# Earlier overflow-sweep decision from per-row span maxima, chunk spans computed only inside the sweep, last part of the sums clear moved to GpSimd, window starts loaded at each step

A Trainium2 kernel in raw Bass, reviewed for correctness before it was run.

## The reference

~~~python
import numpy as np
import jax
import jax.numpy as jnp
def _softmax(x, axis=-1):
    return jax.nn.softmax(x, axis=axis)
def _gelu(x):
    return jax.nn.gelu(x, approximate=True)
def _silu(x):
    return jax.nn.silu(x)
def _sigmoid(x):
    return jax.nn.sigmoid(x)
def _layernorm(x, axis=-1, eps=1e-05):
    m = jnp.mean(x, axis=axis, keepdims=True)
    v = jnp.var(x, axis=axis, keepdims=True)
    return (x - m) / jnp.sqrt(v + eps)
def _scatter_add(tgt, idx, src, axis=0):
    return tgt.at[idx].add(src)
def _segment_sum(src, seg, n):
    return jax.ops.segment_sum(src, seg, n)
kernel_name = 'mk_gnn_resnorm_d1_gnn_r8_6d634c'
def setup_inputs(seed: int=0):
    np.random.seed(seed)
    _w = jnp.asarray
    def _rec_inputs():
        import jax
        import jax.numpy as jnp
        _gk = jax.random.key(seed)
        x = -0.000202 + 1 * jax.random.normal(jax.random.fold_in(_gk, 1), (12500, 64), jnp.float32)
        src = jax.random.randint(jax.random.fold_in(_gk, 2), (400000,), 0, 12500, jnp.int32)
        dst = jnp.minimum((12500 * jax.random.uniform(jax.random.fold_in(_gk, 3), (400000,)) ** 2.0).astype(jnp.int32), 99999)
        _o = jnp.argsort(dst, stable=True)
        src = src[_o]
        dst = dst[_o]
        edge_attr_64 = -8.47137e-05 + 0.99988 * jax.random.normal(jax.random.fold_in(_gk, 11), (400000, 64), jnp.float32)
        return (x, src, dst, edge_attr_64)
    x, src, dst, edge_attr_64 = _rec_inputs()
    def _L0_gnn_setup():
        import jax, jax.numpy as jnp
        import numpy as np
        D = 64
        N_ATOMS = 12500
        N_BONDS = 187500
        def _gated_mlp(x, W1, b1, W2, b2, G1, g1, G2, g2):
            h = jax.nn.silu(x @ W1 + b1)
            h = jax.nn.silu(h @ W2 + b2)
            g = jax.nn.silu(x @ G1 + g1)
            g = jax.nn.sigmoid(g @ G2 + g2)
            return h * g
        key = jax.random.key(seed)
        ks = jax.random.split(key, 8)
        s = 1.0 / np.sqrt(D)
        return {'atom_features': jax.random.normal(ks[0], (N_ATOMS, D), jnp.float32), 'bond_features': jax.random.normal(ks[1], (N_BONDS, D), jnp.float32), 'W1': jax.random.normal(ks[2], (D, D), jnp.float32) * s, 'b1': jnp.zeros((D,), jnp.float32), 'W2': jax.random.normal(ks[3], (D, D), jnp.float32) * s, 'b2': jnp.zeros((D,), jnp.float32), 'G1': jax.random.normal(ks[4], (D, D), jnp.float32) * s, 'g1': jnp.zeros((D,), jnp.float32), 'G2': jax.random.normal(ks[5], (D, D), jnp.float32) * s, 'g2': jnp.zeros((D,), jnp.float32), 'bond_atom_indices': jax.random.randint(ks[6], (N_BONDS, 2), 0, N_ATOMS, jnp.int32)}
    _L0_gnn_all = _L0_gnn_setup()
    _L0_gnn_in = {k: v for k, v in _L0_gnn_all.items() if k in ('W1', 'b1', 'W2', 'b2', 'G1', 'g1', 'G2', 'g2')}
    del _L0_gnn_all
    return {'x': x, 'src': src, 'dst': dst, 'edge_attr_64': edge_attr_64, 'L0_gnn_W1': _L0_gnn_in['W1'], 'L0_gnn_b1': _L0_gnn_in['b1'], 'L0_gnn_W2': _L0_gnn_in['W2'], 'L0_gnn_b2': _L0_gnn_in['b2'], 'L0_gnn_G1': _L0_gnn_in['G1'], 'L0_gnn_g1': _L0_gnn_in['g1'], 'L0_gnn_G2': _L0_gnn_in['G2'], 'L0_gnn_g2': _L0_gnn_in['g2']}
def reference(x, src, dst, edge_attr_64, L0_gnn_W1, L0_gnn_b1, L0_gnn_W2, L0_gnn_b2, L0_gnn_G1, L0_gnn_g1, L0_gnn_G2, L0_gnn_g2):
    import jax
    import jax.numpy as jnp
    def _L0_gnn_ref(atom_features, bond_features, W1, b1, W2, b2, G1, g1, G2, g2, bond_atom_indices):
        import jax, jax.numpy as jnp
        import numpy as np
        D = 64
        N_ATOMS = 12500
        N_BONDS = 187500
        def _gated_mlp(x, W1, b1, W2, b2, G1, g1, G2, g2):
            h = jax.nn.silu(x @ W1 + b1)
            h = jax.nn.silu(h @ W2 + b2)
            g = jax.nn.silu(x @ G1 + g1)
            g = jax.nn.sigmoid(g @ G2 + g2)
            return h * g
        messages = _gated_mlp(bond_features, W1, b1, W2, b2, G1, g1, G2, g2)
        recv = bond_atom_indices[:, 1]
        summed = jax.ops.segment_sum(messages, recv, num_segments=atom_features.shape[0])
        return atom_features + summed
    edge_index_t = jnp.stack([src, dst], axis=1)
    x = _layernorm(x + _L0_gnn_ref(x, edge_attr_64, L0_gnn_W1, L0_gnn_b1, L0_gnn_W2, L0_gnn_b2, L0_gnn_G1, L0_gnn_g1, L0_gnn_G2, L0_gnn_g2, edge_index_t), axis=-1)
    return x
_drawn_inputs = setup_inputs
def setup_inputs(seed=0):
    import zlib
    import numpy as np
    out = dict(_drawn_inputs(seed))
    spreads = {'L0_gnn_b1': (0.0, 0.1),
     'L0_gnn_b2': (0.0, 0.1),
     'L0_gnn_g1': (0.0, 0.327),
     'L0_gnn_g2': (0.0, 0.1)}
    factors = {}
    for name, (base, spread) in spreads.items():
        noise = np.random.default_rng([zlib.crc32(name.encode()), seed]).standard_normal(out[name].shape)
        drawn = base * np.exp(spread * noise) if base else spread * noise
        out[name] = jnp.asarray(drawn.astype(out[name].dtype))
    for name, factor in factors.items():
        out[name] = (out[name] * factor).astype(out[name].dtype)
    return out
~~~

## The kernel before

This version passed the check below.

~~~python
import numpy as np
import concourse.bass as bass
from concourse import mybir
from contextlib import ExitStack
P = 128
D = 64
NODES = 12500
EDGES = 400000
TILE = 128
TILES = 4
HALF = TILE * TILES
CHUNK = 2 * HALF
BODY = 4
CHUNKS = -(-EDGES // (CHUNK * BODY)) * BODY
HALVES = 2 * CHUNKS
HALF_ROWS = 112
HALF_COLS = HALVES // HALF_ROWS
DST_PARTS = slice(0, HALF_COLS // 2), slice(HALF_COLS // 2, HALF_COLS)
WINDOW = 48
BLOCKS = -(-NODES // P)
NODES_PAD = BLOCKS * P
SUM_COLS = -(-NODES_PAD // WINDOW) * WINDOW
HEAD = 2 * BODY
LEAD = 3
SLOTS = 4
NODE_LOADS = 7
SCALE = D // 2
ZEROS = SUM_COLS // 4, SUM_COLS * 5 // 6
WINDOWS = SUM_COLS // WINDOW
LAST_BASE = SUM_COLS - WINDOW
FINAL = 7
FINALS = BLOCKS // FINAL
FOLD = D + D // 2
EPS = 1e-5
assert (FINAL + 1) * D <= HALF
assert HALF_ROWS * HALF_COLS == HALVES and FINALS * FINAL == BLOCKS and CHUNKS % BODY == 0
assert BLOCKS == CHUNKS // BODY
def build(nc, x_nodes, x_edges, dst_halves, dst_tiles, first_weights, second_weights, b_first, b_second, out):
    fp32, fp32r, bf16, i32 = mybir.dt.float32, mybir.dt.float32r, mybir.dt.bfloat16, mybir.dt.int32
    ALU, ACT, AX = mybir.AluOpType, mybir.ActivationFunctionType, mybir.AxisListType
    def exists(c):
        return not isinstance(c, int) or 0 <= c < CHUNKS
    def wait(eng, sem, value):
        if not isinstance(value, int) or value > 0:
            eng.wait_ge(sem, value)
    def pipeline(eng, step):
        for s in range(-LEAD, BODY):
            step(0, s)
        with eng.Fori(1, CHUNKS // BODY - 1) as j:
            for s in range(BODY):
                step(j, s)
        for s in range(BODY + LEAD):
            step(CHUNKS // BODY - 1, s)
    with ExitStack() as ctx:
        def sb(name, shape, dt=fp32):
            return ctx.enter_context(nc.sbuf_tensor(name, shape, dt))
        def ps(name, shape):
            return ctx.enter_context(nc.psum_tensor(name, shape, fp32))
        def sem(name):
            return ctx.enter_context(nc.semaphore(name))
        w1g1 = sb("w1g1", [P, P])
        w1g1_high = sb("w1g1_high", [P, P], fp32r)
        w1g1_low = sb("w1g1_low", [P, P], fp32r)
        w2g2 = sb("w2g2", [P, P])
        b1g1 = sb("b1g1", [P, 1])
        bias_in = sb("bias_in", [P, P])
        bias_rest = sb("bias_rest", [P, 2, P])
        bias_rows = sb("bias_rows", [P, P], bf16)
        bias_ones = sb("bias_ones", [P, P], bf16)
        iota = sb("iota", [P, WINDOW])
        fold = sb("fold", [P, FOLD])
        x_in = [sb(f"x_in{s}", [P, HALF]) for s in range(SLOTS)]
        x_parts = [sb(f"x_parts{s}", [P, 2, HALF], fp32r) for s in range(2)]
        hidden = [sb(f"hidden{s}", [P, 2, HALF]) for s in range(2)]
        silu = [sb(f"silu{s}", [P, 2 * TILES, D]) for s in range(2)]
        gate = [sb(f"gate{s}", [P, 2 * TILES, D]) for s in range(2)]
        msg = [sb(f"msg{s}", [P, 2 * TILES, 2, D]) for s in range(2)]
        msg_low = [sb(f"msg_low{s}", [P, 2 * TILES, 2, D], bf16) for s in range(2)]
        onehot = [sb(f"onehot{s}", [P, 2 * TILES, WINDOW], bf16) for s in range(2)]
        dst_head = sb("dst_head", [HEAD, HALF], i32)
        head_least = sb("head_least", [HEAD, 2])
        head_base = sb("head_base", [HEAD, 1], i32)
        dst_h = sb("dst_h", [HALF_ROWS, HALF_COLS, HALF], i32)
        ends = sb("ends", [HALF_ROWS, 3, HALF_COLS])
        base_span = sb("base_span", [HALF_ROWS, 2, HALF_COLS], i32)
        dst_t = sb("dst_t", [P, HALVES, TILES], i32)
        base = sb("base", [P, HALVES], i32)
        span = sb("span", [1, HALVES], i32)
        chunk_span = sb("chunk_span", [1, CHUNKS], i32)
        most_span = sb("most_span", [1, 1], i32)
        rel = sb("rel", [P, HALVES, TILES])
        target = sb("target", [P, 2, TILES])
        sums = sb("sums", [P, SUM_COLS])
        x_n = sb("x_n", [P, BLOCKS, D])
        x_sum = sb("x_sum", [P, BLOCKS])
        sq = [sb(f"sq{s}", [P, FINAL, D]) for s in range(2)]
        stat = sb("stat", [P, 4, BLOCKS])
        warm = sb("warm", [1, 1])
        p_first = [ps(f"p_first{s}", [P, 2, HALF]) for s in range(2)]
        p_second = ps("p_second", [P, 2 * TILES, 2, D])
        p_seg = [ps(f"p_seg{s}", [P, 512]) for s in range(2)]
        scratch = nc.dram_tensor("base_span_scratch", (2, HALF_ROWS, HALF_COLS), i32, kind="Internal").ap()
        head_scratch = nc.dram_tensor("head_scratch", (HEAD, 1), i32, kind="Internal").ap()
        w1_in, w2_in, b1_in, b2_in = sem("w1_in"), sem("w2_in"), sem("b1_in"), sem("b2_in")
        x_loaded = [sem(f"x_loaded{s}") for s in range(SLOTS)]
        dst_h_in, dst_t_in = [sem(f"dst_h_in{k}") for k in range(2)], [sem(f"dst_t_in{k}") for k in range(2)]
        base_out, base_in = sem("base_out"), sem("base_in")
        head_in, head_step, head_ready = sem("head_in"), sem("head_step"), sem("head_ready")
        head_out, head_base_in = sem("head_out"), sem("head_base_in")
        span_ready, span_out, span_in = sem("span_ready"), sem("span_out"), sem("span_in")
        x_n_in, x_summed, x_centred = sem("x_n_in"), sem("x_summed"), sem("x_centred")
        consts, weights_split = sem("consts"), sem("weights_split")
        bias_ones_ready, bias_step = sem("bias_ones_ready"), sem("bias_step")
        msg_low_zero, sums_zero = sem("msg_low_zero"), sem("sums_zero")
        ends_step, base_ready, rel_ready = sem("ends_step"), sem("base_ready"), sem("rel_ready")
        greatest, spans_ready = sem("greatest"), sem("spans_ready")
        high_ready, parts_ready = sem("high_ready"), sem("parts_ready")
        first_done, hidden_ready = sem("first_done"), sem("hidden_ready")
        second_done, silu_ready, gate_ready = sem("second_done"), sem("silu_ready"), sem("gate_ready")
        onehot_ready, msg_ready = sem("onehot_ready"), sem("msg_ready")
        rest_ready, low_ready = sem("rest_ready"), sem("low_ready")
        seg_done, sums_added = sem("seg_done"), sem("sums_added")
        w_x, w_high, w_parts, w_first = sem("sweep_x"), sem("sweep_high"), sem("sweep_parts"), sem("sweep_first")
        w_hidden, w_second, w_silu, w_gate = sem("sweep_hidden"), sem("sweep_second"), sem("sweep_silu"), sem("sweep_gate")
        w_msg, w_rest, w_low = sem("sweep_msg"), sem("sweep_rest"), sem("sweep_low")
        w_target, w_onehot, w_seg, w_added = sem("sweep_target"), sem("sweep_onehot"), sem("sweep_seg"), sem("sweep_added")
        swept = sem("swept")
        fold_done, y_ready = sem("fold_done"), sem("y_ready")
        squared, summed, var_ready, std_ready = sem("squared"), sem("summed"), sem("var_ready"), sem("std_ready")
        rstd_ready, normed, last_normed = sem("rstd_ready"), sem("normed"), sem("last_normed")
        stored = sem("stored")
        def folded(f):
            return p_first[f // 2 % 2][:, f % 2, :]
        def sweep(eng, chunk_work, sems, before=None, after=None, settle=None):
            eng.wait_ge(spans_ready, 3)
            most = eng.value_load(most_span[0:1, 0:1])
            with eng.If(most > WINDOW - 1):
                if before:
                    before()
                with eng.Fori(0, CHUNKS) as c:
                    wide = eng.value_load(chunk_span[0:1, bass.ds(c, 1)])
                    with eng.If(wide > WINDOW - 1):
                        chunk_work(c)
                    with eng.Else():
                        settle(c) if settle else eng.drain()
                        for sem, by in sems:
                            eng.sem_inc(sem, by)
                if after:
                    after()
        def norm(eng, f, normed):
            cols = slice(f * FINAL, (f + 1) * FINAL)
            eng.wait_ge(rstd_ready, f + 1)
            eng.tensor_tensor(x_n[:, cols, :], x_n[:, cols, :],
                              stat[:, 3, cols].rearrange("p (b o) -> p b o", o=1).broadcast_to([P, FINAL, D]),
                              ALU.mult).then_inc(normed, 1)
        block = ctx.enter_context(nc.Block())
        @block.sync
        def _(sp):
            def load_x(j, s):
                sp.dma_start(x_in[s][:, :], x_edges[:, bass.ds(j * SLOTS + s, 1), :].rearrange("p a n -> p (a n)"))\
                  .then_inc(x_loaded[s], 16)
            def load_dst_h(k):
                part = DST_PARTS[k]
                sp.dma_start(dst_h[:, part, :], dst_halves[:, part, :]).then_inc(dst_h_in[k], 16)
            def load_dst_t(k):
                part = slice(0, HEAD) if k == 0 else slice(HEAD, HALVES)
                sp.dma_start(dst_t[:, part, :], dst_tiles[:, part, :]).then_inc(dst_t_in[k], 16)
            def load_nodes(n):
                part = slice(BLOCKS * n // NODE_LOADS, BLOCKS * (n + 1) // NODE_LOADS)
                sp.dma_start(x_n[:, part, :], x_nodes[:, part, :]).then_inc(x_n_in, 16)
            load_x(0, 0)
            load_x(0, 1)
            sp.dma_start(dst_head[:, :], dst_halves.rearrange("r c n -> (r c) n")[0:HEAD]).then_inc(head_in, 16)
            sp.dma_start(b1g1[:, :], b_first).then_inc(b1_in, 16)
            load_dst_h(0)
            load_x(0, 2)
            load_dst_h(1)
            load_x(0, 3)
            load_dst_t(0)
            sp.wait_ge(head_ready, 1)
            sp.dma_start(head_scratch, head_base[:, :]).then_inc(head_out, 16)
            sp.wait_ge(parts_ready, 2)
            load_x(1, 0)
            sp.wait_ge(head_out, 16)
            sp.dma_start(base[:, 0:HEAD], head_scratch.rearrange("h o -> (h o)").partition_broadcast(P))\
              .then_inc(head_base_in, 16)
            sp.wait_ge(parts_ready, 4)
            load_x(1, 1)
            sp.wait_ge(base_ready, 1)
            sp.dma_start(scratch[0], base_span[:, 0, :]).then_inc(base_out, 16)
            sp.wait_ge(parts_ready, 6)
            load_x(1, 2)
            sp.wait_ge(base_out, 16)
            sp.dma_start(base[:, HEAD:], scratch[0].rearrange("r h -> (r h)")[HEAD:].partition_broadcast(P))\
              .then_inc(base_in, 16)
            sp.wait_ge(parts_ready, 8)
            load_x(1, 3)
            load_dst_t(1)
            for s in range(SLOTS):
                sp.wait_ge(parts_ready, (s + 1 + SLOTS) * 2)
                load_x(2, s)
                for n in range(NODE_LOADS * s // SLOTS, NODE_LOADS * (s + 1) // SLOTS):
                    load_nodes(n)
            with sp.Fori(3, CHUNKS // SLOTS) as j:
                for s in range(SLOTS):
                    sp.wait_ge(parts_ready, (j * SLOTS + (s + 1 - SLOTS)) * 2)
                    load_x(j, s)
            def chunk_work(c):
                sp.wait_ge(w_added, c * WINDOWS + 1)
                sp.dma_start(x_in[0][:, :], x_edges[:, bass.ds(c, 1), :].rearrange("p a n -> p (a n)"))\
                  .then_inc(w_x, 16)
            def before():
                sp.wait_ge(sums_added, HALVES)
                sp.sem_inc(w_x, 16)
            sp.wait_ge(span_ready, 1)
            sp.dma_start(scratch[1], base_span[:, 1, :]).then_inc(span_out, 16)
            sp.wait_ge(span_out, 16)
            sp.dma_start(span[:, :], scratch[1:2].rearrange("k r h -> k (r h)")).then_inc(span_in, 16)
            sweep(sp, chunk_work, [(w_x, 16)], before, settle=lambda c: sp.wait_ge(w_x, c * 16 + 16))
            for f in range(FINALS):
                if f < FINALS - 1:
                    sp.wait_ge(normed, f + 1)
                else:
                    sp.wait_ge(last_normed, 1)
                sp.dma_start(out[:, f * FINAL:(f + 1) * FINAL, :], x_n[:, f * FINAL:(f + 1) * FINAL, :])\
                  .then_inc(stored, 16)
            sp.wait_ge(stored, 16 * FINALS)
        @block.gpsimd
        def _(pool):
            pool.memset(bias_ones[:, :], 0.0).then_inc(bias_ones_ready, 1)
            for k in range(3):
                pool.wait_ge(bias_ones_ready, k + 1)
                pool.memset(bias_ones[32 * k:32 * k + 1, :], 1.0).then_inc(bias_ones_ready, 1)
            pool.wait_ge(bias_ones_ready, 4)
            for s in range(2):
                pool.memset(msg_low[s][:, :, 1, :], 0.0).then_inc(msg_low_zero, 1)
            pool.memset(sums[:, 0:ZEROS[0]], 0.0).then_inc(sums_zero, 1)
            pool.wait_ge(b2_in, 16)
            pool.wait_ge(msg_low_zero, 2)
            pool.tensor_copy(bias_rows[:, :], bias_in[:, :]).then_inc(bias_step, 1)
            pool.wait_ge(bias_step, 1)
            pool.tensor_tensor(bias_rest[:, 0, :], bias_in[:, :], bias_rows[:, :], ALU.subtract).then_inc(bias_step, 1)
            pool.wait_ge(bias_step, 2)
            for k, rows in enumerate((slice(32, 64), slice(64, P))):
                pool.tensor_copy(bias_rows[rows, :], bias_rest[rows, 0, :]).then_inc(bias_step, 1)
                pool.wait_ge(bias_step, 3 + k)
            pool.tensor_tensor(bias_rest[64:P, 1, :], bias_rest[64:P, 0, :], bias_rows[64:P, :], ALU.subtract)\
                .then_inc(bias_step, 1)
            pool.wait_ge(bias_step, 5)
            pool.tensor_copy(bias_rows[64:P, :], bias_rest[64:P, 1, :]).then_inc(bias_step, 1)
            pool.wait_ge(bias_step, 6)
            pool.iota(iota[:, :], [[1, WINDOW]], base=0, channel_multiplier=0,
                      allow_small_or_imprecise_dtypes=True).then_inc(consts, 1)
            pool.memset(fold[:, 0:D], -SCALE / 2 / D).then_inc(consts, 1)
            pool.memset(fold[:, D:], 0.0).then_inc(consts, 1)
            pool.wait_ge(consts, 3)
            for h in range(2):
                pool.affine_select(out=fold[:, 0:D], in_=fold[:, 0:D], compare_op=ALU.not_equal, fill=SCALE / 2 * (1 - 1 / D),
                                   base=-D * h, pattern=[[-1, D]], channel_multiplier=1).then_inc(consts, 1)
                pool.wait_ge(consts, 4 + h)
            pool.memset(sums[:, ZEROS[0]:ZEROS[1]], 0.0).then_inc(sums_zero, 1)
            def upper(ap):
                return ap.bitcast(bf16).rearrange("p t (d two) -> p t d two", two=2)[:, :, :, 1]
            def split(c, s, msg_ready, rest_ready, low_ready):
                pool.wait_ge(msg_ready, c + 1)
                whole, rest = msg[s % 2][:, :, 0, :], msg[s % 2][:, :, 1, :]
                pool.tensor_tensor(rest, whole, upper(whole), ALU.subtract).then_inc(rest_ready, 1)
                pool.wait_ge(rest_ready, c + 1)
                pool.tensor_tensor(msg_low[s % 2][:, :, 0, :], rest, upper(rest), ALU.subtract)\
                    .then_inc(low_ready, 1)
            with pool.Fori(0, CHUNKS // BODY) as j:
                for s in range(BODY):
                    split(j * BODY + s, s, msg_ready, rest_ready, low_ready)
            sweep(pool, lambda c: split(c, 0, w_msg, w_rest, w_low), [(w_rest, 1), (w_low, 1)])
            for f in range(FINALS - 1):
                norm(pool, f, normed)
        @block.scalar
        def _(act):
            act.dma_start(w1g1[:, :], first_weights).then_inc(w1_in, 16)
            act.dma_start(bias_in[:, :], b_second.rearrange("o n -> (o n)").partition_broadcast(P)).then_inc(b2_in, 16)
            act.wait_ge(bias_ones_ready, 4)
            act.activation(warm[:, :], bias_ones[0:1, 0:1], ACT.Silu)
            act.dma_start(w2g2[:, :], second_weights).then_inc(w2_in, 16)
            def high(s, high_ready):
                for h in range(2):
                    rows = slice(D * h, D * h + D)
                    act.activation(x_parts[s % 2][rows, h, :], x_in[s % SLOTS][rows, :], ACT.Copy)\
                       .then_inc(high_ready, 1)
            def first(s, hidden_ready):
                act.activation(hidden[s % 2][:, :, :], p_first[s % 2][:, :, :], ACT.Silu, bias=b1g1[:, 0:1])\
                   .then_inc(hidden_ready, 1)
            def second(s, silu_ready, gate_ready):
                act.activation(silu[s % 2][:, :, :], p_second[:, :, 0, :], ACT.Silu).then_inc(silu_ready, 1)
                act.activation(gate[s % 2][:, :, :], p_second[:, :, 1, :], ACT.Tanh, scale=0.5).then_inc(gate_ready, 1)
            def step(j, s):
                c = j * BODY + s
                if exists(c + 1):
                    if isinstance(j, int) and c == -1:
                        act.wait_ge(b1_in, 16)
                    wait(act, first_done, c + 2)
                    wait(act, second_done, c)
                    first(s + 1, hidden_ready)
                if exists(c + 3):
                    act.wait_ge(x_loaded[(s + 3) % SLOTS], j * 16 + 16 * ((s + 3) // SLOTS + 1))
                    wait(act, first_done, c + 2)
                    high(s + 3, high_ready)
                if exists(c):
                    act.wait_ge(second_done, c + 1)
                    wait(act, msg_ready, c - 1)
                    second(s, silu_ready, gate_ready)
            pipeline(act, step)
            def chunk_work(c):
                act.wait_ge(w_x, c * 16 + 32)
                high(0, w_high)
                act.wait_ge(w_first, c + 1)
                first(0, w_hidden)
                act.wait_ge(w_second, c + 1)
                second(0, w_silu, w_gate)
            sweep(act, chunk_work, [(w_high, 2), (w_hidden, 1), (w_silu, 1), (w_gate, 1)])
            for f in range(FINALS + 1):
                if f < FINALS:
                    act.wait_ge(y_ready, f + 1)
                    if f >= 2:
                        act.wait_ge(summed, f - 1)
                    act.activation(sq[f % 2][:, :, :], x_n[:, f * FINAL:(f + 1) * FINAL, :], ACT.Square)\
                       .then_inc(squared, 1)
                if f:
                    cols = slice((f - 1) * FINAL, f * FINAL)
                    act.wait_ge(var_ready, f)
                    act.activation(stat[:, 2, cols], stat[:, 1, cols], ACT.Sqrt).then_inc(std_ready, 1)
        @block.vector
        def _(dve):
            dve.wait_ge(w1_in, 16)
            dve.tensor_copy(w1g1_high[:, :], w1g1[:, :]).then_inc(weights_split, 1)
            dve.wait_ge(weights_split, 1)
            dve.tensor_tensor(w1g1_low[:, :], w1g1[:, :], w1g1_high[:, :].bitcast(fp32), ALU.subtract)\
               .then_inc(weights_split, 1)
            def low(s, parts_ready):
                for h in range(2):
                    rows, other = slice(D * h, D * h + D), slice(D - D * h, 2 * D - D * h)
                    dve.tensor_tensor(x_parts[s % 2][other, h, :], x_in[s % SLOTS][rows, :],
                                      x_parts[s % 2][rows, h, :].bitcast(fp32), ALU.subtract)\
                       .then_inc(parts_ready, 1)
            def hot(s, relative, onehot_ready):
                dve.tensor_tensor(onehot[s % 2][:, :, :],
                                  iota[:, :].rearrange("p (o w) -> p o w", o=1).broadcast_to([P, 2 * TILES, WINDOW]),
                                  relative.rearrange("p h (i o) -> p (h i) o", o=1)
                                  .broadcast_to([P, 2 * TILES, WINDOW]),
                                  ALU.is_equal).then_inc(onehot_ready, 1)
            def message(s, msg_ready):
                dve.scalar_tensor_tensor(msg[s % 2][:, :, 0, :], gate[s % 2][:, :, :], 1.0, silu[s % 2][:, :, :],
                                         ALU.add, ALU.mult).then_inc(msg_ready, 1)
            def window_starts(j, s):
                return [dve.value_load(base[0:1, bass.ds((j * BODY + s) * 2 + h, 1)], min_val=0, max_val=LAST_BASE)
                        for h in range(2)]
            last_starts = []
            def gated(c, s):
                dve.wait_ge(silu_ready, c + 1)
                dve.wait_ge(gate_ready, c + 1)
                message(s, msg_ready)
            def step(j, s):
                c = j * BODY + s
                if exists(c + 3):
                    dve.wait_ge(high_ready, (c + 4) * 2)
                    wait(dve, first_done, c + 2)
                    low(s + 3, parts_ready)
                if isinstance(j, int) and c == -2:
                    head_windows()
                    windows(0)
                if isinstance(j, int) and c == -1:
                    windows(1)
                if isinstance(j, int) and c == 1:
                    dve.memset(sums[:, ZEROS[1]:], 0.0).then_inc(sums_zero, 1)
                if isinstance(j, int) and c == CHUNKS:
                    spread()
                if isinstance(j, int) and c == 0:
                    gated(c, s)
                    dve.wait_ge(dst_t_in[0], 16)
                    dve.wait_ge(head_base_in, 16)
                    relative(0)
                    dve.wait_ge(consts, 5)
                if exists(c) and s == 0:
                    dve.wait_ge(rel_ready, j + 1)
                if exists(c):
                    wait(dve, seg_done, c - 1)
                    hot(s, rel[:, bass.ds(c * 2, 2), :], onehot_ready)
                if exists(c) and not (isinstance(j, int) and c == 0):
                    gated(c, s)
                if isinstance(j, int) and c == CHUNKS - 2:
                    last_starts.extend(window_starts(j, s + k) for k in range(-2, 2))
                if isinstance(j, int) and c == 2:
                    dve.wait_ge(sums_zero, 3)
                if exists(c - 2):
                    starts = last_starts[c + 2 - CHUNKS] if last_starts else window_starts(j, s - 2)
                    dve.wait_ge(seg_done, c - 1)
                    for h in range(2):
                        wait(dve, sums_added, c * 2 + (h - 4))
                        dve.tensor_tensor(sums[:, bass.ds(starts[h], WINDOW)], sums[:, bass.ds(starts[h], WINDOW)],
                                          p_seg[s % 2][:, h * WINDOW:(h + 1) * WINDOW], ALU.add)\
                           .then_inc(sums_added, 1)
                if isinstance(j, int):
                    for k, at in enumerate((3, CHUNKS - BODY, CHUNKS - BODY + 1)):
                        if c == at:
                            spans(k)
                if s == 3 and exists(c) and exists(c + BODY):
                    if isinstance(j, int) and j == 0:
                        dve.wait_ge(dst_t_in[1], 16)
                        dve.wait_ge(base_in, 16)
                    relative(j + 1)
                if not isinstance(j, int) or j > 0:
                    if s == 1:
                        centre_sum(j)
                    if s == 3:
                        centre(j)
                    if isinstance(j, int) and c == CHUNKS:
                        centre_sum(j + 1)
                    if isinstance(j, int) and c == CHUNKS + 1:
                        centre(j + 1)
            def relative(j):
                halves = bass.ds(j * (2 * BODY), 2 * BODY)
                dve.tensor_tensor(rel[:, halves, :], dst_t[:, halves, :],
                                  base[:, halves].rearrange("p (h o) -> p h o", o=1).broadcast_to([P, 2 * BODY, TILES]),
                                  ALU.subtract).then_inc(rel_ready, 1)
            def centre_sum(j):
                dve.wait_ge(x_n_in, 16 * NODE_LOADS)
                b = bass.ds(j - 1, 1)
                dve.tensor_reduce(x_sum[:, b], x_n[:, b, :], AX.X, ALU.add).then_inc(x_summed, 1)
            def centre(j):
                dve.wait_ge(x_summed, j)
                b = bass.ds(j - 1, 1)
                x_b = x_n[:, b, :].rearrange("p a d -> p (a d)")
                dve.tensor_scalar(x_b, x_b, float(D), x_sum[:, b], ALU.mult, ALU.subtract).then_inc(x_centred, 1)
            def head_windows():
                dve.wait_ge(head_in, 16)
                dve.tensor_reduce(head_least[:, 0:1], dst_head[:, :], AX.X, ALU.min).then_inc(head_step, 1)
                dve.wait_ge(head_step, 1)
                dve.tensor_scalar(head_least[:, 1:2], head_least[:, 0:1], 0.0, float(LAST_BASE), ALU.max, ALU.min)\
                   .then_inc(head_step, 1)
                dve.wait_ge(head_step, 2)
                dve.tensor_copy(head_base[:, :], head_least[:, 1:2]).then_inc(head_ready, 1)
            def windows(k):
                part = DST_PARTS[k]
                dve.wait_ge(dst_h_in[k], 16)
                dve.tensor_reduce(ends[:, 0, part], dst_h[:, part, :], AX.X, ALU.min).then_inc(ends_step, 1)
                if k == 0:
                    return
                dve.wait_ge(ends_step, 2)
                dve.tensor_scalar(ends[:, 2, :], ends[:, 0, :], 0.0, float(LAST_BASE), ALU.max, ALU.min)\
                   .then_inc(ends_step, 1)
                dve.wait_ge(ends_step, 3)
                dve.tensor_copy(base_span[:, 0, :], ends[:, 2, :]).then_inc(base_ready, 1)
            def spans(k):
                part = slice(-(-HALF_COLS * k // 3), -(-HALF_COLS * (k + 1) // 3))
                dve.tensor_reduce(ends[:, 1, part], dst_h[:, part, :], AX.X, ALU.max).then_inc(greatest, 1)
                if k == 2:
                    dve.wait_ge(greatest, 3)
                    dve.tensor_tensor(base_span[:, 1, :], ends[:, 1, :], ends[:, 2, :], ALU.subtract)\
                       .then_inc(span_ready, 1)
            def spread():
                dve.wait_ge(span_in, 16)
                dve.tensor_reduce(chunk_span[:, :], span[:, :].rearrange("p (c h) -> p c h", h=2), AX.X, ALU.max)\
                   .then_inc(spans_ready, 1)
                dve.wait_ge(spans_ready, 1)
                dve.tensor_reduce(most_span[:, :], chunk_span[:, :], AX.X, ALU.max).then_inc(spans_ready, 2)
            pipeline(dve, step)
            def chunk_work(c):
                dve.wait_ge(w_high, c * 2 + 2)
                low(0, w_parts)
                halves = bass.ds(c * 2, 2)
                dve.tensor_scalar(target[:, :, :], rel[:, halves, :], float(WINDOW), float(1 << 20),
                                  ALU.is_lt, ALU.mult).then_inc(w_target, 1)
                dve.wait_ge(w_target, c * (2 + WINDOWS) + 1)
                dve.tensor_tensor(target[:, :, :], target[:, :, :], dst_t[:, halves, :], ALU.add).then_inc(w_target, 1)
                dve.wait_ge(w_silu, c + 1)
                dve.wait_ge(w_gate, c + 1)
                message(0, w_msg)
                with dve.Fori(0, WINDOWS) as w:
                    n = c * WINDOWS + w
                    dve.wait_ge(w_target, c * (2 + WINDOWS) + w + 2)
                    hot(0, target[:, :, :], w_onehot)
                    dve.wait_ge(w_onehot, n + 1)
                    dve.tensor_scalar(target[:, :, :], target[:, :, :], float(WINDOW), None, ALU.subtract)\
                       .then_inc(w_target, 1)
                    dve.wait_ge(w_seg, n + 1)
                    window = bass.ds(w * WINDOW, WINDOW)
                    dve.tensor_tensor(sums[:, window], sums[:, window], p_seg[0][:, 0:WINDOW], ALU.add)\
                       .then_inc(w_added, 1)
            def before():
                dve.wait_ge(sums_added, HALVES)
                dve.sem_inc(w_added, 1)
            sweep(dve, chunk_work, [(w_parts, 2), (w_target, 2 + WINDOWS), (w_msg, 1), (w_onehot, WINDOWS),
                                    (w_added, WINDOWS)], before,
                  after=lambda: dve.drain().then_inc(swept, 1))
            def residual(f):
                cols = slice(f * FINAL, (f + 1) * FINAL)
                dve.wait_ge(fold_done, f + 1)
                if f == 0:
                    dve.wait_ge(x_centred, BLOCKS)
                x_f = x_n[:, cols, :].rearrange("p b d -> p (b d)")
                dve.tensor_tensor(x_f, x_f, folded(f)[:, 0:FINAL * D], ALU.add).then_inc(y_ready, 1)
            def variance(f):
                cols = slice(f * FINAL, (f + 1) * FINAL)
                dve.wait_ge(squared, f + 1)
                dve.tensor_reduce(stat[:, 0, cols], sq[f % 2][:, :, :], AX.X, ALU.add).then_inc(summed, 1)
                dve.wait_ge(summed, f + 1)
                dve.tensor_scalar(stat[:, 1, cols], stat[:, 0, cols], 1.0 / D, EPS * SCALE * SCALE, ALU.mult, ALU.add)\
                   .then_inc(var_ready, 1)
            def inverse(f):
                cols = slice(f * FINAL, (f + 1) * FINAL)
                dve.wait_ge(std_ready, f + 1)
                dve.reciprocal(stat[:, 3, cols], stat[:, 2, cols]).then_inc(rstd_ready, 1)
            for f in range(FINALS + 2):
                if f < FINALS:
                    residual(f)
                if 0 < f <= FINALS:
                    variance(f - 1)
                if f > 1:
                    inverse(f - 2)
            norm(dve, FINALS - 1, last_normed)
        @block.tensor
        def _(pe):
            def keep_warm(n):
                for _ in range(n):
                    pe.matmul(p_first[0][:, 0, :], bias_ones[:, :],
                              bias_ones[:, :].rearrange("p (o n) -> p o n", o=1).broadcast_to([P, TILES, P]),
                              start=True, stop=True, skip_group_check=True)
            pe.wait_ge(bias_ones_ready, 4)
            keep_warm(14)
            pe.wait_ge(weights_split, 2)
            def first(s, first_done):
                for h in range(2):
                    for k, w in enumerate((w1g1_high, w1g1_low)):
                        last = pe.matmul(p_first[s % 2][:, h, :], w[:, :], x_parts[s % 2][:, h, :],
                                         start=(k == 0), stop=(k == 1))
                last.then_inc(first_done, 1)
            def second(s, second_done):
                for h in range(2):
                    pe.matmul(p_second[:, h * TILES:(h + 1) * TILES, :, :], bias_ones[:, :],
                              bias_rows[:, :].rearrange("p (o n) -> p o n", o=1).broadcast_to([P, TILES, P]),
                              start=True, stop=False, skip_group_check=True)
                for t in range(2 * TILES):
                    h, i = divmod(t, TILES)
                    last = pe.matmul(p_second[:, t, :, :], hidden[s % 2][:, h, i * TILE:(i + 1) * TILE],
                                     w2g2[:, :], start=False, stop=True, skip_group_check=True)
                last.then_inc(second_done, 1)
            def segment(s, windows, seg_done):
                for t in range(2 * TILES):
                    n = t // TILES if windows == 2 else 0
                    window = p_seg[s % 2][:, n * WINDOW:(n + 1) * WINDOW]
                    tiles = 2 * TILES // windows
                    parts = msg[s % 2][:, t, :, :].rearrange("p k d -> p (k d)").bitcast(bf16)\
                        .rearrange("p (d two) -> p d two", two=2)[:, :, 1]
                    pe.matmul(window, parts, onehot[s % 2][:, t, :], start=(t % tiles == 0), stop=False,
                              skip_group_check=True)
                    last = pe.matmul(window, msg_low[s % 2][:, t, :, :], onehot[s % 2][:, t, :],
                                     start=False, stop=(t % tiles == tiles - 1), skip_group_check=True)
                last.then_inc(seg_done, 1)
            def step(j, s):
                c = j * BODY + s
                if exists(c + 2):
                    pe.wait_ge(parts_ready, (c + 3) * 2)
                    wait(pe, hidden_ready, c + 1)
                    first(s + 2, first_done)
                if exists(c + 1):
                    if isinstance(j, int) and c == -1:
                        pe.wait_ge(bias_step, 6)
                        pe.wait_ge(w2_in, 16)
                    pe.wait_ge(hidden_ready, c + 2)
                    wait(pe, silu_ready, c + 1)
                    wait(pe, gate_ready, c + 1)
                    second(s + 1, second_done)
                if exists(c - 1):
                    if isinstance(j, int) and c == CHUNKS:
                        keep_warm(12)
                    pe.wait_ge(onehot_ready, c)
                    pe.wait_ge(low_ready, c)
                    wait(pe, sums_added, c * 2 - 4)
                    segment(s - 1, 2, seg_done)
            pipeline(pe, step)
            def chunk_work(c):
                pe.wait_ge(w_parts, c * 2 + 2)
                first(0, w_first)
                pe.wait_ge(w_hidden, c + 1)
                second(0, w_second)
                with pe.Fori(0, WINDOWS) as w:
                    n = c * WINDOWS + w
                    pe.wait_ge(w_low, c + 1)
                    pe.wait_ge(w_onehot, n + 1)
                    pe.wait_ge(w_added, n + 1)
                    segment(0, 1, w_seg)
            sweep(pe, chunk_work, [(w_first, 1), (w_second, 1), (w_seg, WINDOWS)],
                  before=lambda: pe.wait_ge(sums_added, HALVES),
                  after=lambda: pe.wait_ge(swept, 1))
            keep_warm(4)
            pe.wait_ge(consts, 5)
            pe.wait_ge(sums_added, HALVES)
            for f in range(FINALS):
                if f >= 4:
                    pe.wait_ge(y_ready, f - 3)
                for b in range(FINAL):
                    n = f * FINAL + b
                    last = pe.matmul(folded(f)[:, b * D:b * D + FOLD], sums[:, n * P:(n + 1) * P], fold[:, :],
                                     start=True, stop=True, skip_group_check=True)
                last.then_inc(fold_done, 1)
def kernel(x, src, dst, edge_attr_64, L0_gnn_W1, L0_gnn_b1, L0_gnn_W2, L0_gnn_b2,
           L0_gnn_G1, L0_gnn_g1, L0_gnn_G2, L0_gnn_g2):
    import concourse.bacc as bacc
    from concourse.bass_utils import run_bass_kernel_spmd
    f32 = np.float32
    e = np.zeros((CHUNKS * CHUNK, D), f32)
    e[:EDGES] = np.asarray(edge_attr_64)
    d = np.full((CHUNKS * CHUNK,), NODES, np.int32)
    d[:EDGES] = np.asarray(dst)
    n = np.zeros((NODES_PAD, D), f32)
    n[:NODES] = np.asarray(x)
    w1g1 = np.concatenate([np.asarray(L0_gnn_W1), np.asarray(L0_gnn_G1)], 1)
    w2g2 = np.zeros((P, P), f32)
    w2g2[:D, :D], w2g2[D:, D:] = np.asarray(L0_gnn_W2), np.asarray(L0_gnn_G2)
    arrays = {
        "x_nodes": n.reshape(BLOCKS, P, D).transpose(1, 0, 2),
        "x_edges": e.reshape(CHUNKS, 2, HALF, D).transpose(1, 3, 0, 2).reshape(P, CHUNKS, HALF),
        "dst_halves": d.reshape(HALF_ROWS, HALF_COLS, HALF),
        "dst_tiles": d.reshape(HALVES, TILES, TILE).transpose(2, 0, 1),
        "w_first": np.concatenate([w1g1, w1g1], 0),
        "w_second": w2g2,
        "b_first": np.concatenate([np.asarray(L0_gnn_b1), np.asarray(L0_gnn_g1)]).reshape(P, 1),
        "b_second": np.concatenate([np.asarray(L0_gnn_b2), np.asarray(L0_gnn_g2)]).reshape(1, P),
    }
    arrays = {k: np.ascontiguousarray(v) for k, v in arrays.items()}
    nc = bacc.Bacc("TRN2", target_bir_lowering=False, num_devices=1)
    args = [nc.dram_tensor(k, v.shape, mybir.dt.from_np(v.dtype), kind="ExternalInput").ap()
            for k, v in arrays.items()]
    out = nc.dram_tensor("out", (P, BLOCKS, D), mybir.dt.float32, kind="ExternalOutput").ap()
    build(nc, *args, out)
    r = run_bass_kernel_spmd(nc, [arrays], core_ids=[0])
    return np.ascontiguousarray(r.results[0]["out"].transpose(1, 0, 2).reshape(NODES_PAD, D)[:NODES])
~~~

## The change

The change shortens the kernel's tail. The test for an over-wide window now uses one maximum per row: 112 values go through a small DRAM scratch to one partition and are reduced there, so every engine can decide one step earlier and without the 784-wide reduction. Per-chunk spans are computed only when the sweep actually runs. VectorE also sheds the last part of clearing `sums`, which goes to GpSimd between its first two splits, and reads window starts from `base` in each step instead of preloading the final eight.

~~~diff
--- before.py
+++ after.py
@@ -84,8 +84,10 @@
         ends = sb("ends", [HALF_ROWS, 3, HALF_COLS])
         base_span = sb("base_span", [HALF_ROWS, 2, HALF_COLS], i32)
         dst_t = sb("dst_t", [P, HALVES, TILES], i32)
         base = sb("base", [P, HALVES], i32)
+        row_span = sb("row_span", [HALF_ROWS, 1], i32)
+        row_spans = sb("row_spans", [1, HALF_ROWS], i32)
         span = sb("span", [1, HALVES], i32)
         chunk_span = sb("chunk_span", [1, CHUNKS], i32)
         most_span = sb("most_span", [1, 1], i32)
         rel = sb("rel", [P, HALVES, TILES])
@@ -99,22 +101,24 @@
         p_first = [ps(f"p_first{s}", [P, 2, HALF]) for s in range(2)]
         p_second = ps("p_second", [P, 2 * TILES, 2, D])
         p_seg = [ps(f"p_seg{s}", [P, 512]) for s in range(2)]
         scratch = nc.dram_tensor("base_span_scratch", (2, HALF_ROWS, HALF_COLS), i32, kind="Internal").ap()
+        row_scratch = nc.dram_tensor("row_span_scratch", (HALF_ROWS, 1), i32, kind="Internal").ap()
         head_scratch = nc.dram_tensor("head_scratch", (HEAD, 1), i32, kind="Internal").ap()
         w1_in, w2_in, b1_in, b2_in = sem("w1_in"), sem("w2_in"), sem("b1_in"), sem("b2_in")
         x_loaded = [sem(f"x_loaded{s}") for s in range(SLOTS)]
         dst_h_in, dst_t_in = [sem(f"dst_h_in{k}") for k in range(2)], [sem(f"dst_t_in{k}") for k in range(2)]
         base_out, base_in = sem("base_out"), sem("base_in")
         head_in, head_step, head_ready = sem("head_in"), sem("head_step"), sem("head_ready")
+        row_ready, row_out, row_in = sem("row_ready"), sem("row_out"), sem("row_in")
         head_out, head_base_in = sem("head_out"), sem("head_base_in")
         span_ready, span_out, span_in = sem("span_ready"), sem("span_out"), sem("span_in")
         x_n_in, x_summed, x_centred = sem("x_n_in"), sem("x_summed"), sem("x_centred")
         consts, weights_split = sem("consts"), sem("weights_split")
         bias_ones_ready, bias_step = sem("bias_ones_ready"), sem("bias_step")
         msg_low_zero, sums_zero = sem("msg_low_zero"), sem("sums_zero")
         ends_step, base_ready, rel_ready = sem("ends_step"), sem("base_ready"), sem("rel_ready")
-        greatest, spans_ready = sem("greatest"), sem("spans_ready")
+        greatest, most_ready, chunk_span_ready = sem("greatest"), sem("most_ready"), sem("chunk_span_ready")
         high_ready, parts_ready = sem("high_ready"), sem("parts_ready")
         first_done, hidden_ready = sem("first_done"), sem("hidden_ready")
         second_done, silu_ready, gate_ready = sem("second_done"), sem("silu_ready"), sem("gate_ready")
         onehot_ready, msg_ready = sem("onehot_ready"), sem("msg_ready")
@@ -131,13 +135,14 @@
         stored = sem("stored")
         def folded(f):
             return p_first[f // 2 % 2][:, f % 2, :]
         def sweep(eng, chunk_work, sems, before=None, after=None, settle=None):
-            eng.wait_ge(spans_ready, 3)
+            eng.wait_ge(most_ready, 1)
             most = eng.value_load(most_span[0:1, 0:1])
             with eng.If(most > WINDOW - 1):
                 if before:
                     before()
+                eng.wait_ge(chunk_span_ready, 1)
                 with eng.Fori(0, CHUNKS) as c:
                     wide = eng.value_load(chunk_span[0:1, bass.ds(c, 1)])
                     with eng.If(wide > WINDOW - 1):
                         chunk_work(c)
@@ -213,8 +218,12 @@
                 sp.wait_ge(sums_added, HALVES)
                 sp.sem_inc(w_x, 16)
             sp.wait_ge(span_ready, 1)
             sp.dma_start(scratch[1], base_span[:, 1, :]).then_inc(span_out, 16)
+            sp.wait_ge(row_ready, 1)
+            sp.dma_start(row_scratch, row_span[:, :]).then_inc(row_out, 16)
+            sp.wait_ge(row_out, 16)
+            sp.dma_start(row_spans[:, :], row_scratch.rearrange("r o -> o r")).then_inc(row_in, 16)
             sp.wait_ge(span_out, 16)
             sp.dma_start(span[:, :], scratch[1:2].rearrange("k r h -> k (r h)")).then_inc(span_in, 16)
             sweep(sp, chunk_work, [(w_x, 16)], before, settle=lambda c: sp.wait_ge(w_x, c * 16 + 16))
             for f in range(FINALS):
@@ -267,9 +276,13 @@
                 pool.tensor_tensor(rest, whole, upper(whole), ALU.subtract).then_inc(rest_ready, 1)
                 pool.wait_ge(rest_ready, c + 1)
                 pool.tensor_tensor(msg_low[s % 2][:, :, 0, :], rest, upper(rest), ALU.subtract)\
                     .then_inc(low_ready, 1)
-            with pool.Fori(0, CHUNKS // BODY) as j:
+            for s in range(BODY):
+                split(s, s, msg_ready, rest_ready, low_ready)
+                if s == 0:
+                    pool.memset(sums[:, ZEROS[1]:], 0.0).then_inc(sums_zero, 1)
+            with pool.Fori(1, CHUNKS // BODY) as j:
                 for s in range(BODY):
                     split(j * BODY + s, s, msg_ready, rest_ready, low_ready)
             sweep(pool, lambda c: split(c, 0, w_msg, w_rest, w_low), [(w_rest, 1), (w_low, 1)])
             for f in range(FINALS - 1):
@@ -349,12 +362,8 @@
                                   ALU.is_equal).then_inc(onehot_ready, 1)
             def message(s, msg_ready):
                 dve.scalar_tensor_tensor(msg[s % 2][:, :, 0, :], gate[s % 2][:, :, :], 1.0, silu[s % 2][:, :, :],
                                          ALU.add, ALU.mult).then_inc(msg_ready, 1)
-            def window_starts(j, s):
-                return [dve.value_load(base[0:1, bass.ds((j * BODY + s) * 2 + h, 1)], min_val=0, max_val=LAST_BASE)
-                        for h in range(2)]
-            last_starts = []
             def gated(c, s):
                 dve.wait_ge(silu_ready, c + 1)
                 dve.wait_ge(gate_ready, c + 1)
                 message(s, msg_ready)
@@ -368,12 +377,8 @@
                     head_windows()
                     windows(0)
                 if isinstance(j, int) and c == -1:
                     windows(1)
-                if isinstance(j, int) and c == 1:
-                    dve.memset(sums[:, ZEROS[1]:], 0.0).then_inc(sums_zero, 1)
-                if isinstance(j, int) and c == CHUNKS:
-                    spread()
                 if isinstance(j, int) and c == 0:
                     gated(c, s)
                     dve.wait_ge(dst_t_in[0], 16)
                     dve.wait_ge(head_base_in, 16)
@@ -385,14 +390,15 @@
                     wait(dve, seg_done, c - 1)
                     hot(s, rel[:, bass.ds(c * 2, 2), :], onehot_ready)
                 if exists(c) and not (isinstance(j, int) and c == 0):
                     gated(c, s)
-                if isinstance(j, int) and c == CHUNKS - 2:
-                    last_starts.extend(window_starts(j, s + k) for k in range(-2, 2))
+                if isinstance(j, int) and c == CHUNKS - 1:
+                    most()
                 if isinstance(j, int) and c == 2:
                     dve.wait_ge(sums_zero, 3)
                 if exists(c - 2):
-                    starts = last_starts[c + 2 - CHUNKS] if last_starts else window_starts(j, s - 2)
+                    starts = [dve.value_load(base[0:1, bass.ds(c * 2 + (h - 4), 1)], min_val=0, max_val=LAST_BASE)
+                              for h in range(2)]
                     dve.wait_ge(seg_done, c - 1)
                     for h in range(2):
                         wait(dve, sums_added, c * 2 + (h - 4))
                         dve.tensor_tensor(sums[:, bass.ds(starts[h], WINDOW)], sums[:, bass.ds(starts[h], WINDOW)],
@@ -455,14 +461,13 @@
                 if k == 2:
                     dve.wait_ge(greatest, 3)
                     dve.tensor_tensor(base_span[:, 1, :], ends[:, 1, :], ends[:, 2, :], ALU.subtract)\
                        .then_inc(span_ready, 1)
-            def spread():
-                dve.wait_ge(span_in, 16)
-                dve.tensor_reduce(chunk_span[:, :], span[:, :].rearrange("p (c h) -> p c h", h=2), AX.X, ALU.max)\
-                   .then_inc(spans_ready, 1)
-                dve.wait_ge(spans_ready, 1)
-                dve.tensor_reduce(most_span[:, :], chunk_span[:, :], AX.X, ALU.max).then_inc(spans_ready, 2)
+                    dve.wait_ge(span_ready, 1)
+                    dve.tensor_reduce(row_span[:, :], base_span[:, 1, :], AX.X, ALU.max).then_inc(row_ready, 1)
+            def most():
+                dve.wait_ge(row_in, 16)
+                dve.tensor_reduce(most_span[:, :], row_spans[:, :], AX.X, ALU.max).then_inc(most_ready, 1)
             pipeline(dve, step)
             def chunk_work(c):
                 dve.wait_ge(w_high, c * 2 + 2)
                 low(0, w_parts)
@@ -485,8 +490,11 @@
                     window = bass.ds(w * WINDOW, WINDOW)
                     dve.tensor_tensor(sums[:, window], sums[:, window], p_seg[0][:, 0:WINDOW], ALU.add)\
                        .then_inc(w_added, 1)
             def before():
+                dve.wait_ge(span_in, 16)
+                dve.tensor_reduce(chunk_span[:, :], span[:, :].rearrange("p (c h) -> p c h", h=2), AX.X, ALU.max)\
+                   .then_inc(chunk_span_ready, 1)
                 dve.wait_ge(sums_added, HALVES)
                 dve.sem_inc(w_added, 1)
             sweep(dve, chunk_work, [(w_parts, 2), (w_target, 2 + WINDOWS), (w_msg, 1), (w_onehot, WINDOWS),
                                     (w_added, WINDOWS)], before,
@@ -570,9 +578,9 @@
                     wait(pe, gate_ready, c + 1)
                     second(s + 1, second_done)
                 if exists(c - 1):
                     if isinstance(j, int) and c == CHUNKS:
-                        keep_warm(12)
+                        keep_warm(10)
                     pe.wait_ge(onehot_ready, c)
                     pe.wait_ge(low_ready, c)
                     wait(pe, sums_added, c * 2 - 4)
                     segment(s - 1, 2, seg_done)
~~~

## The check

The check is the build for the chip, then a run in the instruction-level simulator with its race detector on. The run must end, and the outputs must be finite and agree with the reference within bounds. The ways it can end:

A. it passes
B. a data race: two accesses to the same memory (SBUF, PSUM or DRAM) that nothing orders, a PSUM bank conflict among them
C. a semaphore race: a wait that different increments can meet, or an increment or clear that is not ordered with a wait and can change what the wait sees
D. deadlock or hang: instructions wait on each other for ever, whether the build finds the cycle, the simulator stops, or the run times out
E. NaN or inf turns up in an output or on the way
F. wrong values: finite, but they differ from the reference by more than the check allows
G. a read of memory that was never written or still holds another tile's data, or an access out of bounds
H. the build refuses the kernel: no space, an operand or instruction that the hardware rules do not allow, or a check of the builder such as low-precision accumulation
I. the chip stops the program with an error

## The review, before the run

Constants: CHUNKS = 392, HALVES = 784, SUM_COLS = 12576, ZEROS = (3144, 10480), HEAD = 8, 98 trips of BODY = 4.

**Decision chain.**
- `spans(2)` runs at c = 389. It writes `base_span[:, 1, :]`, waits `span_ready` 1, then reduces into `row_span` and raises `row_ready`. The same-engine read after write is guarded.
- SP waits `row_ready`, stores, waits `row_out` 16, then loads `row_spans` with `row_in`.
- `most()` waits `row_in` 16, and every engine waits `most_ready` 1 before `value_load`.
- Each of these semaphores has one producer and reaches its full count once.
- 112 rows × 7 columns cover all 784 halves, so the maximum is the old one.

**Deadlock.** DVE now blocks at c = 391, before the adds for chunk 389, on a DMA that SP issues after its load loop.
- SP's last load waits `parts_ready` ≥ (97·4 + 4 − 4)·2 = 776, which means lows 0..387. DVE finishes low 387 at step 384.
- After that SP needs only `span_ready` and `row_ready`, both raised at step 389. There is no cycle.

**Clearing `sums`.**
- Pool now gives all three `sums_zero` increments. The third memset follows `split(0, ...)`, which needs `msg_ready` 1, raised by DVE at c = 0.
- DVE waits `sums_zero` 3 at c == 2, ahead of its first add. Pool's memset depends on nothing DVE does at or after that point.
- The regions 0:3144, 3144:10480 and 10480:12576 tile the buffer. PE reads `sums` after `sums_added` HALVES, which is transitively after the memset.

**Peeled Pool loop.** Four static splits plus `Fori(1, 98)` give 4 + 97·4 = 392. The waits c + 1 keep the same values. Reuse of `msg_low` stays ordered by `seg_done`, then message, then `msg_ready`.

**Window starts.**
- `base[0:1, ds(c*2 + (h-4), 1)]` equals the old (c−2)·2 + h. It spans 0 at c = 2 to 783 at c = 393.
- Steps 2 and 3 read columns 0..3, below HEAD and covered by `head_base_in`. Later columns follow `base_in`, waited on at the end of step 3.
- The expression form already appears in the `sums_added` wait.
- At most two start registers are live at once, where eight were held before.

**Sweep branch.**
- DVE's `before()` waits `span_in`, produces `chunk_span`, and every engine waits `chunk_span_ready` 1 before the loop. SP issued the `span` load before entering the sweep, so nothing circles.
- On the drawn data the branch should not be taken. At the sparse end there are about 16 edges per node, so 512 edges span about 32 nodes with a deviation near 1.4, against a limit of 47. Padded halves add a span of 0 or a few nodes.

**Least trusted place.** With the branch not taken, nobody waits for `span_in`; the old `spread()` always did.
- The DMA into `span` then has no observed completion.
- `span` has no reader on that path, and its source `scratch[1]` was ordered by `span_out`. No conflicting access therefore exists for a race.
- SP still issues 14 output stores afterwards and waits `stored` 224, so in time the load ends long before the kernel.
- Only an implicit semaphore clear or an outstanding-DMA check at kernel end could object. The code shows neither.

**PSUM.** `keep_warm(10)` writes `p_first[0]` after PE has waited `hidden_ready` 392 at step 390, so ScalarE's reads are done. The folds start after `sums_added` HALVES. Entering the tail earlier removes no ordering, because `y_ready`, `rstd_ready`, `normed` and `x_centred` are each waited on explicitly.

**Space and shapes.**
- The SBUF total is about 182,000 bytes per partition, under the roughly 208 KiB the Trainium skill's "SBUF — State Buffer" page gives as usable.
- About 79 semaphores are declared, against the 256 on the core, of which some are reserved.
- `row_scratch.rearrange("r o -> o r")` is [1, 112] with unit step and matches `row_spans`. The [112, 1] store has the form of the existing `head_base` store.
- The int32 max reductions handle small integers, exact in the fp32 datapath.

**Numerics.** The data path is unchanged.

Chances: A 0.85, B 0.03, C 0.04, D 0.03, E 0.005, F 0.015, G 0.01, H 0.015, I 0.005.
Forecast: A.

## The result

The version failed with a semaphore race.

~~~text
SemaphoreRace: The program ends on core 0 but no engine of the core is ordered after these semaphore increments. Wait for each on core 0 before the program ends (a plain Pool drain also waits for Pool's own DMAs):
  semaphore $124 span_in: SP (I-153) (incremented it to 16)
~~~

## The repair

A later version passed the same check. Against the failing version:

~~~diff
--- before.py
+++ after.py
@@ -233,6 +233,7 @@
                     sp.wait_ge(last_normed, 1)
                 sp.dma_start(out[:, f * FINAL:(f + 1) * FINAL, :], x_n[:, f * FINAL:(f + 1) * FINAL, :])\
                   .then_inc(stored, 16)
+            sp.wait_ge(span_in, 16)
             sp.wait_ge(stored, 16 * FINALS)
         @block.gpsimd
         def _(pool):
~~~

## Why

**The fault.** One DMA signals a semaphore that no engine waits on along the path taken. SP issues this in every run:

`sp.dma_start(span[:, :], scratch[1:2].rearrange("k r h -> k (r h)")).then_inc(span_in, 16)`

Before the change its waiter was `dve.wait_ge(span_in, 16)` at the head of `spread()`. VectorE called `spread()` from `step` at c == CHUNKS, which the last static trip of `pipeline` always reaches (j = 97, s = 4, so c = 392). The wait was therefore unconditional.

The change deletes `spread()` and moves that wait, with the `chunk_span` reduction, into VectorE's `before()`. `sweep` calls `before()` only inside `with eng.If(most > WINDOW - 1):`. The decision no longer needs `span`: `most()` waits `row_in` and reduces `row_spans`. The consumer of `span` thus became conditional, while its producer on SP, ahead of SP's own `sweep` call, stayed unconditional.

**How the message comes about.** When `most` is at most 47, every engine skips the block.
- SP does not wait `span_in` itself. After issuing the load it goes to `sweep`, then to the output stores.
- SP's last wait, `sp.wait_ge(stored, 16 * FINALS)`, requires 16 · 14 = 224 on another semaphore. It says that the stores landed and names nothing about `span_in`.
- VectorE, the only engine whose code names a wait on `span_in`, never reaches it.

At the end `span_in` has been raised to 16 and nothing is ordered after that. The tool says so: "no engine of the core is ordered after these semaphore increments", with `semaphore $124 span_in: SP (I-153) (incremented it to 16)`. Only one instruction in the code increments `span_in`, so I-153 is that load. Only `span_in` is listed. The new `row_out` and `row_in` are both waited outside any branch.

That the branch was not taken is inferred. The message fits it, since a taken branch would have run `dve.wait_ge(span_in, 16)`, and a node spread of about 32 per half against the limit of 47 also points that way. `most` itself is not printed.

**The repair.** It is one line, `sp.wait_ge(span_in, 16)`, placed before the final `stored` wait and outside `sweep`.
- Branch not taken: SP now ends only after the load has signalled its full count.
- Branch taken: VectorE has already needed the same value, so SP's wait passes. Nothing clears or reuses the semaphore.
- No cycle can arise. SP issues the load before it reaches the new wait, and every wait that SP makes ahead of the load has already passed by then.

This is a cure and not merely a silencer. It adds the order between the DMA's completion and the end of the program that the not-taken path lacked. It leaves a load whose result is unused when the sweep is skipped. Moving the load into SP's `before()` would remove that work as well as the unmatched increment (not run).

The rest of the change has no part in this failure: the `sums` memset on GpSimd, the peeled Pool loop, the per-step `value_load` of `base`, and `keep_warm(10)`. The later version passed and the repair diff touches none of them.

**Not settled.** No run shows the taken branch, so the moved `chunk_span` reduction and its `chunk_span_ready` wait are untested by the evidence shown.

## On a chip

In this run probably only the checker objects: by the code, `span` has no reader when the sweep is skipped, and SP still issues 14 stores and waits for them before it ends. Whether a load that outlived the program could write `span` or raise `span_in` under a following kernel is shown nowhere; the Trainium skill's "DMA: Bandwidth & Descriptors" page asks for a dedicated semaphore that is 0 at its first DMA use and is waited for in multiples of 16, and says that completion is not FIFO per issuing engine.

## The review in hindsight

The review found the exact place and then chose another letter. Under "Least trusted place" it wrote "With the branch not taken, nobody waits for `span_in`; the old `spread()` always did", which is the fault, yet it forecast A at 0.85 and gave C 0.04.

The wrong step is the pair of dismissals that follows. "No conflicting access therefore exists for a race" answers the data race, case B, and not the semaphore question, which concerns an increment that nothing is ordered after. "So in time the load ends long before the kernel" puts elapsed time in the place of order: the `stored` wait is on a different semaphore, and the message shows that here the checker did not take it to order the increment of `span_in`.

It then wrote that "an outstanding-DMA check at kernel end could object. The code shows neither." The code gave a hint. The passing version ends with `sp.wait_ge(stored, 16 * FINALS)`, whose only purpose is to observe the last DMAs, and every other DMA semaphore outside the sweep has a wait that is reached unconditionally. Listing each `dma_start` semaphore with its waiter on the not-taken path leaves `span_in` as the only one without a wait. The review's own estimate said that this path is the one run.

Its other findings, on deadlock, `sums_zero`, window starts and counts, are not contradicted by the result.

## What to carry to other kernels

When a change moves a consumer into a conditional block, check whether its producer moved too. For each path through the branch, list every DMA semaphore and find the wait that is ordered after its full count; under this check a DMA whose data nobody reads can still need one before the program ends, as the `span` load did here (for Pool's own DMAs the tool message also credits a plain Pool drain). A wait on another DMA's semaphore does not always supply that order (here the `stored` wait did not), and the likelihood that enough time has passed does not supply it.
